# A change to a kernel

A Trainium2 kernel in raw Bass. Each change is traced through the code before it is run; then its result is given, and at the end why.

## The inputs

From the reference program:

~~~python
kernel_name = 'mk_adaln_ffn_d2_seqx_r8_380e8b'
~~~

The reference program's inputs, by name, type and shape:

~~~text
x: float32 [128, 32, 512]
cond_128: float32 [128, 128]
fside_S_0: float32 [32]
L0_cond_W0: float32 [128, 128]
L0_cond_b0: float32 [128]
L0_cond_W1: float32 [128, 128]
L0_cond_b1: float32 [128]
L0_cond_W2: float32 [128, 8]
L0_cond_b2: float32 [8]
L0_cond_weight: float32 [8, 32, 32, 1]
L0_cond_bias_k: float32 [8, 32]
L0_ffn_W_base: float32 [512, 512]
L0_ffn_b_base: float32 [512]
L0_ffn_lora_A: float32 [16, 8, 512]
L0_ffn_lora_B: float32 [16, 512, 8]
L0_ffn_router_W: float32 [16, 512]
L0_ffn_router_b: float32 [16]
L0_ffn_domain_prior: float32 [16]
L0_ffn_active: int32 [4]
L1_cond_weight: float32 [32, 8, 9]
L1_cond_c_weight: float32 [32, 128]
L1_ffn_base_W: float32 [512, 512]
L1_ffn_gate_W: float32 [28, 512]
L1_ffn_lora_A: float32 [28, 8, 512]
L1_ffn_lora_B: float32 [28, 512, 8]
~~~

## The kernel

This version passes the check below. Parts that the changes do not touch are left out, as marked.

~~~python
import numpy as np
import concourse.bass as bass
from concourse import mybir
from contextlib import ExitStack
P = 128
BATCH, CH, D = 128, 32, 512
BT = P // CH
NT = BATCH // BT
HC = D // P
NPH, NQ = 4, D // 4
GROUPS, GC, TAPS = 4, 8, 9
CG = BT * GROUPS
WIN = 12
KIM = WIN * GC
KC = KIM + BT
NQP = NQ + 2
E0, ACT0, R = 16, 4, 8
L0N = ACT0 * R
ZS = R + 1
Z0N = ACT0 * ZS
# ... lines 21 to 26 left out
MK = 8
UA = 3
# ... lines 29 to 31 left out
UNROLL, LAG = 4, 2
C_COND, C_W0, C_W1, C_W2, C_B2, C_B0, C_B1, C_FS, C_CW = 0, 128, 256, 384, 392, 400, 401, 402, 434
C_END = C_CW + CH
# ... lines 35 to 45 left out
    def count(self, of=1, part=1):
        return self.c * of + part if self.i is None else self.i * (UNROLL * of) + (self.c * of + part)
    def live(self):
        return self.i is not None or 0 <= self.c < NT
# ... lines 50 to 57 left out
def build(nc, x, xt, pack, kw, rows_a, rows_b, router, active, b_base, w0, w1, a1, b1, wc, out):
# ... lines 59 to 63 left out
    with ctx:
# ... lines 65 to 68 left out
        def sem(name):
            return ctx.enter_context(nc.semaphore(name))
        scratch = nc.dram_tensor("x1_scratch", (NT, P, NPH, NQP), f32, kind="Internal").ap()
        pack_sb = sb("pack_sb", [P, C_END])
        kw_sb = sb("kw_sb", [MK, CH * CH + CH])
        rows_sb = sb("rows_sb", [P, HC, E0, ZS])
        b1_sb = sb("b1_sb", [K1, 2, D])
        rt_sb = sb("rt_sb", [1, 2, E0])
        act_sb = sb("act_sb", [1, ACT0], i32)
        b0_raw = sb("b0_raw", [K0, D])
        w_sb = sb("w_sb", [P, HC, D])
        a1_sb = sb("a1_sb", [P, HC, H1N])
        wc_sb = sb("wc_sb", [KC, 2, GROUPS, NPH * GC])
        w0_hi = sb("w0_hi", [P, HC, Z0N + D], f32r)
        w0_lo = sb("w0_lo", [P, HC, Z0N + D], f32r)
        w1_hi = sb("w1_hi", [P, HC, D], f32r)
# ... lines 85 to 87 left out
        b0_round = sb("b0_round", [K0, D], f32r)
        b0_stack = sb("b0_stack", [K0, D], f32r)
        b1_hi = sb("b1_hi", [K1, 2, D], f32r)
        b1_lo = sb("b1_lo", [K1, 2, D], f32r)
        mix = sb("mix", [P, NT, P])
        mix_raw = sb("mix_raw", [P, CH // BT * BATCH])
        ident = sb("ident", [P, P])
        ident_r = sb("ident_r", [P, P], f32r)
        ones = sb("ones", [P, P])
        ones_r = sb("ones_r", [P, P], f32r)
        a0 = sb("a0", [P, HC, Z0N])
        minus_lo_row = sb("minus_lo_row", [P, 1])
        iota_e_i = sb("iota_e_i", [P, E1], i32)
        iota_e = sb("iota_e", [P, E1])
# ... lines 102 to 109 left out
        att_t = sb("att_t", [MK, BATCH])
        beta0 = sb("beta0", [P, NT])
        beta1 = sb("beta1", [P, CH])
        beta1_rows = sb("beta1_rows", [KC, NT, CH])
        beta5 = sb("beta5", [P, NT, 5])
        rs0 = sb("rs0", [P, Z0N])
# ... lines 116 to 119 left out
        vrow = sb("vrow", [P, ACT0])
        z_add = sb("z_add", [P, NT, Z0N])
# ... lines 122 to 139 left out
        win = sb("win", [KC, 2, CG, NQ])
# ... lines 141 to 143 left out
        logits = sb("logits", [P, E1])
# ... lines 145 to 159 left out
        p_u, p_y0, p_chy, p_t = pb("p_u", 2), pb("p_y0", 2), pb("p_chy", 3), pb("p_t")
        p_cv, p_h1, p_y1 = p_chy[:, 0:512], p_chy[:, 512:1024], p_chy[:, 1024:1536]
        p_mix = p_chy[:, 512:1536]
        p_g1t = p_t[0:K1, 0:2 * P].rearrange("p (a n) -> p a n", a=2)
        p_g0t = p_t[0:K0, 2 * P:3 * P]
        NY = D // 2
        ZA, ZB, ZE = 512 - Z0N - NY, 512, 512 + NY
        HALVES = {"a": (slice(ZA, ZB), slice(0, Z0N + NY)), "b": (slice(ZB, ZE), slice(Z0N + NY, Z0N + D))}
        p_z0 = p_y0[:, ZA:ZA + Z0N]
        p_x1 = p_y0[:, ZA + Z0N:ZE]
        ld_pack, ld_kw, ld_rows_a, ld_rows_b, ld_rt = sem("ld_pack"), sem("ld_kw"), sem("ld_rows_a"), sem("ld_rows_b"), sem("ld_rt")
        ld_act, ld_w1 = sem("ld_act"), sem("ld_w1")
# ... lines 172 to 176 left out
        win_loaded = [sem(f"win_loaded{n}") for n in range(2)]
# ... lines 178 to 184 stand in the diff
        am_rec_done, att_done, att_t_mm, att_t_done = sem("am_rec_done"), sem("att_done"), sem("att_t_mm"), sem("att_t_done")
# ... lines 186 to 192 stand in the diff
        w0_hi_act, w0_lo_done = sem("w0_hi_act"), sem("w0_lo_done")
        w1_hi_done, w1_lo_done = sem("w1_hi_done"), sem("w1_lo_done")
        a1_hi_done, a1_lo_done = sem("a1_hi_done"), sem("a1_lo_done")
        b0_round_done, b0_done = sem("b0_round_done"), sem("b0_done")
        b1_hi_done, b1_lo_done = sem("b1_hi_done"), sem("b1_lo_done")
# ... lines 198 to 204 stand in the diff
        cv_mm = sem("cv_mm")
# ... lines 206 to 208 left out
        g0_tr, g0t_done, y0_mm, x1_done = sem("g0_tr"), sem("g0t_done"), sem("y0_mm"), sem("x1_done")
        c1_tr, c1_hi_done, c1_lo_done = sem("c1_tr"), sem("c1_hi_done"), sem("c1_lo_done")
        h1_mm, logits_done, top_done, top_i_done, ntop_done = sem("h1_mm"), sem("logits_done"), sem("top_done"), sem("top_i_done"), sem("ntop_done")
# ... lines 212 to 219 left out
        def is_last(tile):
            return tile.i is None and tile.c == NT - 1
        def at(tile, c):
            return tile.i is None and tile.c == c
        def y1_bank(tile):
            return p_u[:, 0:512] if is_last(tile) else p_y1
        def after(eng, semaphore, tile, ahead=0, of=1, part=1):
            t = tile + ahead
            if t.live():
                eng.wait_ge(semaphore, t.count(of, part))
        def after_dma(eng, semaphores, tile, ahead=0, count=16):
            t = tile + ahead
# ... lines 232 to 240 stand in the diff
            return a.rearrange("p r (a o) -> p a r o", o=GC)
        def mix_blocks(tiles, n, b):
            rows = slice(b * CH, (b + 1) * CH)
            return (mix[rows, tiles, b * CH + n:(b + 1) * CH:BT],
                    p_mix[n * CH:(n + 1) * CH, :].rearrange("p (m t b) -> p t b m", b=BT, t=NT)[:, tiles, b])
        RAW = CH // BT * BATCH // 2
# ... lines 247 to 252 left out
        FIRST, REST = slice(0, UNROLL), slice(UNROLL, NT)
# ... lines 254 to 256 left out
        def _(sp):
            def load_w0(c):
                sp.dma_start(w_sb[:, c, :], w0[:, c * D:(c + 1) * D]).then_inc(ld_w0[c], 16)
            def load_xt(t):
                sp.dma_start(xt_sb[:, t % 4, :], xt[t]).then_inc(xt_loaded[t % 4], 16)
# ... lines 262 to 271 left out
            for k in range(ACT0):
                expert = sp.value_load(act_sb[0:1, k:k + 1], min_val=0, max_val=E0 - 1)
                sp.dma_start(b0_raw[k * R:(k + 1) * R], rows_b[bass.ds(expert, 1)].rearrange("e (r d) -> (e r) d", r=R)
                             ).then_inc(ld_rows_b, 16)
# ... lines 276 to 296 stand in the diff
                if (s + -1).live():
# ... lines 298 to 321 left out
        def _(pool):
# ... lines 323 to 331 left out
            pool.affine_select(out=minus_lo_row[:], in_=minus_lo_row[:], compare_op=ALU.not_equal, fill=-1.0,
                               base=-(3 * L0N + 2), pattern=[[0, 1]], channel_multiplier=1).then_inc(lomask_2, 1)
            pool.wait_ge(lomask_2, 1)
            pool.affine_select(out=minus_lo_row[:], in_=minus_lo_row[:], compare_op=ALU.not_equal, fill=-1.0,
# ... lines 336 to 343 stand in the diff
            for k in range(ACT0):
                pool.tensor_copy(a0[:, :, k * ZS:(k + 1) * ZS], rows_sb[:, :, bass.ds(experts[k], 1), :].rearrange("p c e n -> p c (e n)")
                                 ).then_inc(a0_done, 1)
            pool.wait_ge(vlog_done, 1)
            pool.tensor_tensor(vall[:], prior_log[:], rt_sb[:, 0], ALU.add).then_inc(vall_done, 1)
            pool.wait_ge(vall_done, 1)
# ... lines 350 to 364 stand in the diff
                        pool.wait_ge(beta5_done, 1)
                    after(pool, wc_beta_done, s, -1)
# ... lines 367 to 374 stand in the diff
                        for n in range(2 * s.c - 2, 2 * s.c):
# ... lines 376 to 381 stand in the diff
                    if at(s, 1) or at(s, 2):
                        pool.wait_ge(mix_rest_done, MIX_REST // 2 * s.c)
                    after(pool, g0_beta_done, s)
                    after(pool, cv_mm, s, -2)
# ... lines 386 to 391 stand in the diff
            act.dma_start(rt_sb[:], router.rearrange("p (a e) -> p a e", a=2)).then_inc(ld_rt, 16)
            def xt_high(t):
                after_dma(act, xt_loaded, t)
                after(act, u_mm["a"], t, -2)
                after(act, u_mm["b"], t, -2)
                nc.scalar.copy(xt_hi[:, t.mod(2)], xt_sb[:, t.mod(4)]).then_inc(xt_hi_done, 1)
# ... lines 398 to 406 left out
            def u_high(t, half):
                banks, cols = HALVES[half]
                after(act, u_mm[half], t)
                after(act, mixed_mm, t, -4)
                nc.scalar.copy(u_hi[:, t.mod(4), cols], p_u[:, banks]).then_inc(u_hi_done[half], 1)
# ... lines 412 to 433 left out
            act.wait_ge(mix_zeroed, 1)
            act.wait_ge(mix_mm, 1)
# ... lines 436 to 446 stand in the diff
                    nc.scalar.copy(g1t_hi[:], p_g1t).then_inc(g1t_hi_done, 1)
                def c1_high(v):
                    after(act, c1_tr, v)
                    after(act, y1_mm, v, -2)
                    nc.scalar.copy(by_group(c1_hi[:, v.mod(2)]), by_phases(c1)).then_inc(c1_hi_done, 1)
                def z0_exponent(v):
# ... lines 453 to 512 stand in the diff
            V = nc.vector
            V.memset(ones[:], 1.0).then_inc(ones_done, 1)
            dve.wait_ge(ones_done, 1)
            V.tensor_copy(ones_r[:], ones[:]).then_inc(ones_r_done, 1)
# ... lines 517 to 522 stand in the diff
                                ALU.subtract).then_inc(xt_lo_done, 1)
            first, second, third = (Tile(None, t) for t in range(3))
            def mix_low(t, wait=None):
                after(dve, mixt_hi_done, t)
                if wait is not None:
                    wait()
                V.tensor_tensor(mix_lo[:, t.mod(4)], mix[:, t.n(), :], mix_hi[:, t.mod(4)].bitcast(f32),
                                ALU.subtract).then_inc(mixt_lo_done, 1)
# ... lines 531 to 537 left out
            def u_low(t, half):
                banks, cols = HALVES[half]
                after(dve, u_hi_done[half], t)
                V.tensor_tensor(u_lo[:, t.mod(4), cols], p_u[:, banks], u_hi[:, t.mod(4), cols].bitcast(f32),
                                ALU.subtract).then_inc(u_lo_done[half], 1)
# ... lines 543 to 546 left out
            def w1_low(n):
                half = slice(n * HC // 2, (n + 1) * HC // 2)
                dve.wait_ge(w1_hi_done, n + 1)
                V.tensor_tensor(w1_lo[:, half], w_sb[:, half], w1_hi[:, half].bitcast(f32),
                                ALU.subtract).then_inc(w1_lo_done, 1)
            def z_rows(tiles, n):
# ... lines 553 to 556 left out
                logits = z_add[:, tiles].rearrange("p t (s n) -> p t s n", n=ZS)[:, :, :, R]
                V.tensor_tensor(logits, logits, vrow[:].unsqueeze(1).to_broadcast([P, count, ACT0]),
# ... lines 559 to 576 stand in the diff
            V.tensor_scalar(att[:], am_exp[:], am_rec[:], None, ALU.mult).then_inc(att_done, 1)
            dve.wait_ge(w0_hi_act, 1)
            w0_low(1)
            dve.wait_ge(att_t_mm, 1)
# ... lines 581 to 618 stand in the diff
                    after_dma(dve, y_stored, v, -2)
# ... lines 620 to 622 left out
                def residual(v):
                    after(dve, y0_mm, v)
                    after_dma(dve, x_loaded, v)
                    after_dma(dve, x1_stored, v, -4)
                    V.tensor_tensor(x1[:, v.mod(4), :, 1:1 + NQ], p_x1.rearrange("p (f q) -> p f q", q=NQ),
                                    x_sb[:, v.mod(4), :].rearrange("p (f q) -> p f q", f=NPH), ALU.add).then_inc(x1_done, 1)
                def c1_transposed(v):
                    after(dve, cv_mm, v)
                    after(dve, c1_hi_done, v, -1)
                    after(dve, c1_lo_done, v, -1)
                    V.transpose(c1[:], p_cv).then_inc(c1_tr, 1)
                def c1_low(v):
                    after(dve, c1_hi_done, v)
                    V.tensor_tensor(by_group(c1_lo[:, v.mod(2)]), by_phases(c1),
                                    by_group(c1_hi[:, v.mod(2)].bitcast(f32)), ALU.subtract).then_inc(c1_lo_done, 1)
                def g1t_low(v):
                    after(dve, g1t_hi_done, v)
                    V.tensor_tensor(g1t_lo[:], p_g1t, g1t_hi[:].bitcast(f32), ALU.subtract).then_inc(g1t_lo_done, 1)
                def z0_logits(v):
                    after(dve, z0_mm, v)
                    if at(v, 0):
                        dve.wait_ge(z_add_done, 1)
                    V.tensor_tensor(z0[:], p_z0, z_add[:, v.n(), :], ALU.add).then_inc(z0_done, 1)
                    after(dve, z0_done, v)
                    V.tensor_reduce(z0_nmax[:], by_slot(z0[:])[:, :, R], X, ALU.max, negate=True).then_inc(z0_nmax_done, 1)
                def g0_scaled(v):
# ... lines 649 to 657 left out
                    V.tensor_copy(g0s[:, 0:3 * L0N].rearrange("p (a n) -> p a n", n=L0N)[:, 0:3:2, :],
                                  g0[:].unsqueeze(1).to_broadcast([P, 2, L0N])).then_inc(g0_hi_done, 1)
# ... lines 660 to 723 stand in the diff
                    V.max(top[:], logits[:]).then_inc(top_done, 1)
# ... lines 725 to 752 left out
                if is_last(s + -LAG):
                    output(s + -3)
# ... lines 755 to 770 stand in the diff
        def _(pe):
            mm = nc.tensor.matmul
# ... lines 773 to 780 left out
            def column_sums(psum, rows, hi, lo):
                for c in range(HC):
                    mm(psum, ones_r[:, 0:rows], hi[:, c], start=c == 0, stop=False)
                    last = mm(psum, ones_r[:, 0:rows], lo[:, c], start=False, stop=c == HC - 1)
                return last
# ... lines 786 to 789 left out
            def u_half(t, half):
                banks, cols = HALVES[half]
                after(pe, xt_hi_done, t)
                after(pe, u_lo_done[half], t, -1)
                hi_passes(p_u[:, banks], u_operands(t, cols), True)
                after(pe, xt_lo_done, t)
                lo_passes(p_u[:, banks], u_operands(t, cols), True).then_inc(u_mm[half], 1)
# ... lines 797 to 802 stand in the diff
            by_batch = [slice(b * CH, (b + 1) * CH) for b in range(BT)]
# ... lines 804 to 809 stand in the diff
            banks, cols = HALVES["b"]
            def first_chunk(n):
# ... lines 812 to 826 stand in the diff
            last.then_inc(mix_mm, 1)
# ... lines 828 to 850 stand in the diff
                    after(pe, mixt_lo_done, v)
                    after(pe, x1_done, v, -1)
                    for half in "ab":
                        banks, cols = HALVES[half]
# ... lines 855 to 864 left out
                def low_rank_0(v):
                    after(pe, g0t_done, v)
                    if at(v, 0):
                        pe.wait_ge(b0_done, 1)
                    mm(p_y0[:, ZA + Z0N:ZB], g0t[:], b0_stack[:, 0:NY], start=False, stop=True, skip_group_check=True)
                    mm(p_y0[:, ZB:ZE], g0t[:], b0_stack[:, NY:D], start=False, stop=True).then_inc(y0_mm, 1)
                def conv(v):
                    after_dma(pe, win_loaded, v, 0, 16 * (WIN // NPH))
                    after(pe, c1_tr, v, -1)
# ... lines 874 to 880 stand in the diff
                            rows = slice(j * CH, (j + 1) * CH)
                            last = mm(p_cv[rows, :].rearrange("p (b g m) -> p b g m", b=BT, g=GROUPS)[:, :, g], wc_sb[:, v.mod(2), g, :],
                                      win[:, v.mod(2)].rearrange("p (b g) q -> p b g q", g=GROUPS)[:, :, g, rows],
                                      start=True, stop=True)
                    last.then_inc(cv_mm, 1)
# ... lines 886 to 891 stand in the diff
                def low_rank_1(v, between=lambda: None):
                    ranks = [(g1t_hi[:, a, :], g1t_lo[:, a, :], b1_hi[:, a, :], b1_lo[:, a, :]) for a in range(2)]
# ... lines 894 to 898 left out
                def lows_1(v):
# ... lines 900 to 902 left out
                    if at(v, 0):
# ... lines 904 to 911 stand in the diff
                def base_1(v, between=lambda: None):
                    full = [(c1_hi[:, v.mod(2), c, :], c1_lo[:, v.mod(2), c, :], w1_hi[:, c, :], w1_lo[:, c, :]) for c in range(HC)]
# ... lines 914 to 944 left out
                elif is_last(s + -1):
# ... lines 946 to 950 left out
                    transpose_g1(s + -LAG)
                elif is_last(s + -LAG):
# ... lines 953 to 986 stand in the diff
def by_phase(a):
    return np.ascontiguousarray(a.reshape(*a.shape[:-1], NQ, NPH).swapaxes(-1, -2)).reshape(a.shape)
# ... lines 989 to 1006 left out
    w1 = by_phase(i["L1_ffn_base_W"].T).reshape(NQ, NPH * D)
# ... lines 1008 to 1036 left out
~~~

## The check

Each version is built for the chip and then run in the instruction-level simulator with its race detector on. The run must end, and the outputs must be finite and agree with the reference within bounds. A version can fail by a data race, a semaphore race, a deadlock, NaN or inf, wrong values, a read of memory that it has not written, or a refusal by the build. The simulator fills memory that was never written with NaN and refuses most reads of bytes that still belong to an earlier tile.

## Change 1, to the kernel above

~~~diff
--- before.py
+++ after.py
@@ -178,7 +178,7 @@
         y_stored = [sem(f"y_stored{n}") for n in range(2)]
         zeroed_id, ident_done, ones_done = sem("zeroed_id"), sem("ident_done"), sem("ones_done")
         iotas_done, mix_zeroed, x1_padded = sem("iotas_done"), sem("mix_zeroed"), sem("x1_padded")
-        batch_rows_done, lomask_0, lomask_1, lomask_2, lomask_done = sem("batch_rows_done"), sem("lomask_0"), sem("lomask_1"), sem("lomask_2"), sem("lomask_done")
+        batch_rows_done, batch_rows_0, lomask_0, lomask_1, lomask_2, lomask_done = sem("batch_rows_done"), sem("batch_rows_0"), sem("lomask_0"), sem("lomask_1"), sem("lomask_2"), sem("lomask_done")
         u1_mm, m1_done = sem("u1_mm"), sem("m1_done")
         u2_mm, m2_done = sem("u2_mm"), sem("m2_done")
         am_mm, am_done, am_max_done, am_exp_done = sem("am_mm"), sem("am_done"), sem("am_max_done"), sem("am_exp_done")
@@ -186,7 +186,7 @@
         beta1_mm, beta1_done, beta0_mm, beta0_done = sem("beta1_mm"), sem("beta1_done"), sem("beta0_mm"), sem("beta0_done")
         beta1_moved, wc_beta_done = sem("beta1_moved"), sem("wc_beta_done")
         mix_mm, mix_act_done, mix_dve_done = sem("mix_mm"), sem("mix_act_done"), sem("mix_dve_done")
-        raw_act_done, raw_dve_done, mix_rest_done = sem("raw_act_done"), sem("raw_dve_done"), sem("mix_rest_done")
+        raw_act_done, mix_rest_done = sem("raw_act_done"), sem("mix_rest_done")
         iota_e_done, a0_done, a0_hi_done, a0_lo_done = sem("iota_e_done"), sem("a0_done"), sem("a0_hi_done"), sem("a0_lo_done")
         ident_r_done = sem("ident_r_done")
         ones_r_done, w0_hi_dve, rsw0_mm, rsw0_done = sem("ones_r_done"), sem("w0_hi_dve"), sem("rsw0_mm"), sem("rsw0_done")
@@ -198,7 +198,8 @@
         zrow_mm, rs0_done, vlog_done, vall_done = sem("zrow_mm"), sem("rs0_done"), sem("vlog_done"), sem("vall_done")
         vrow_done, z_mul_done, z_add_done = sem("vrow_done"), sem("z_mul_done"), sem("z_add_done")
         beta5_ones, beta5_hi, beta5_lo, beta5_done = sem("beta5_ones"), sem("beta5_hi"), sem("beta5_lo"), sem("beta5_done")
-        eps_done = sem("eps_done")
+        eps_done, z_rest_mul, z_rest_done = sem("eps_done"), sem("z_rest_mul"), sem("z_rest_done")
+        rsw0b_done = sem("rsw0b_done")
         xt_hi_done, xt_lo_done, mixt_hi_done, mixt_lo_done = sem("xt_hi_done"), sem("xt_lo_done"), sem("mixt_hi_done"), sem("mixt_lo_done")
         u_mm, u_hi_done, u_lo_done = ({h: sem(f"{name}_{h}") for h in "ab"} for name in ("u_mm", "u_hi_done", "u_lo_done"))
         mixed_mm, vact_done, vrow_mm, copied_b = sem("mixed_mm"), sem("vact_done"), sem("vrow_mm"), sem("copied_b")
@@ -232,9 +233,10 @@
             if t.live():
                 m = len(semaphores)
                 eng.wait_ge(semaphores[t.mod(m)], (t.over(m) + 1) * count)
-        p_mlp, p_rs0, p_vrow = p_y0[:, 512:512 + P], p_y0[:, 640:640 + Z0N], p_y0[:, 680:680 + ACT0]
+        p_mlp, p_vrow = p_y0[:, 512:512 + P], p_y0[:, 680:680 + ACT0]
         p_am, p_att, p_beta0 = p_t[:, 0:MK], p_t[0:MK, P:2 * P], p_t[:, 2 * P:2 * P + NT]
-        p_beta1, p_rsw0 = p_cv[:, 0:CH], p_cv
+        p_beta1 = p_cv[:, 0:CH]
+        p_rs0, p_rsw0 = p_cv[:, 0:Z0N], {"a": p_cv[:, Z0N:Z0N + NY], "b": p_t[:, 0:NY]}
         def by_phases(a):
             return a[:].rearrange("p (a r o) -> p a r o", r=NPH, o=GC)
         def by_group(a):
@@ -276,21 +278,21 @@
             for n in range(2):
                 sp.dma_start(b0_raw[3 * L0N + 3 + n:3 * L0N + 4 + n], b_base).then_inc(copied_b, 16)
             sp.dma_start(x_sb[:, 0, :], x_v[0]).then_inc(x_loaded[0], 16)
+            sp.wait_ge(w0_lo_done, HC)
+            sp.dma_start(w_sb[:], w1.rearrange("p (c d) -> p c d", c=HC)).then_inc(ld_w1, 16)
             sp.dma_start(a1_sb[:], a1.rearrange("p (c n) -> p c n", c=HC)).then_inc(ld_a1, 16)
             load_xt(3)
+            sp.wait_ge(ld_rows_b, 16 * ACT0)
+            for n in range(1, 3):
+                sp.dma_start(b0_raw[n * L0N:(n + 1) * L0N], b0_raw[0:L0N]).then_inc(copied_b, 16)
             sp.wait_ge(beta1_done, 1)
             for b in range(BT):
                 sp.dma_start(beta1_rows[KIM + b:KIM + b + 1], beta1[b:BATCH:BT, :]).then_inc(beta1_moved, 16)
-            sp.wait_ge(ld_rows_b, 16 * ACT0)
-            for n in range(1, 3):
-                sp.dma_start(b0_raw[n * L0N:(n + 1) * L0N], b0_raw[0:L0N]).then_inc(copied_b, 16)
             sp.dma_start(x_sb[:, 1, :], x_v[1]).then_inc(x_loaded[1], 16)
+            sp.wait_ge(xt_lo_done, 1)
+            load_xt(4)
             for n in range(2):
                 sp.dma_start(wc_sb[0:KIM, n], wc.rearrange("k (g n) -> k g n", g=GROUPS)).then_inc(ld_wc, 16)
-            sp.wait_ge(xt_lo_done, 1)
-            load_xt(4)
-            sp.wait_ge(w0_lo_done, HC)
-            sp.dma_start(w_sb[:], w1.rearrange("p (c d) -> p c d", c=HC)).then_inc(ld_w1, 16)
             b1_v = b1.rearrange("p (a d) -> p a d", a=2)
             sp.dma_start(b1_sb[:], b1_v).then_inc(ld_b1, 16)
             def step(s):
@@ -336,8 +338,10 @@
                                base=-(3 * L0N + 4), pattern=[[0, 1]], channel_multiplier=1).then_inc(lomask_done, 1)
             for f in range(2):
                 pool.memset(x1[:, :, :, f * (NQP - 1):f * (NQP - 1) + 1], 0.0).then_inc(x1_padded, 1)
-            for n in range(0, NT, UNROLL):
-                pool.memset(mix[:, n:n + UNROLL, :], 0.0).then_inc(mix_zeroed, 1)
+            def zero_mix(groups):
+                for n in groups:
+                    pool.memset(mix[:, n * UNROLL:(n + 1) * UNROLL, :], 0.0).then_inc(mix_zeroed, 1)
+            zero_mix(range(0, 3))
             pool.wait_ge(ld_act, 16)
             experts = [pool.value_load(act_sb[0:1, k:k + 1], min_val=0, max_val=E0 - 1) for k in range(ACT0)]
             pool.wait_ge(ld_rows_a, 16)
@@ -350,15 +354,25 @@
             for k in range(ACT0):
                 pool.tensor_copy(vact[:, k:k + 1], vall[:, bass.ds(experts[k], 1)]).then_inc(vact_done, 1)
             pool.wait_ge(ident_done, 1)
-            pool.wait_ge(mix_zeroed, NT // UNROLL)
+            pool.wait_ge(mix_zeroed, 3)
             pool.wait_ge(a0_done, ACT0)
             pool.wait_ge(vact_done, ACT0)
-            for n in range(2):
-                if n:
-                    pool.wait_ge(batch_rows_done, n)
-                pool.tensor_copy(win[KIM:KC, n].rearrange("k (b g) q -> k b (g q)", g=GROUPS),
-                                 ident[KIM:KC, KIM:KC].unsqueeze(2).to_broadcast([BT, BT, GROUPS * NQ])).then_inc(batch_rows_done, 1)
-            pool.wait_ge(batch_rows_done, 2)
+            pool.tensor_copy(win[KIM:KC, 1].rearrange("k (b g) q -> k b (g q)", g=GROUPS),
+                             ident[KIM:KC, KIM:KC].unsqueeze(2).to_broadcast([BT, BT, GROUPS * NQ])).then_inc(batch_rows_done, 1)
+            pool.wait_ge(batch_rows_done, 1)
+            zero_mix(range(3, NT // UNROLL))
+            def z_rows_rest():
+                count = REST.stop - REST.start
+                pool.wait_ge(rs0_done, 1)
+                pool.wait_ge(vrow_done, 1)
+                pool.wait_ge(beta0_done, 1)
+                pool.tensor_tensor(z_add[:, REST], rs0[:].unsqueeze(1).to_broadcast([P, count, Z0N]),
+                                   beta0[:, REST].unsqueeze(2).to_broadcast([P, count, Z0N]), ALU.mult).then_inc(z_rest_mul, 1)
+                pool.wait_ge(z_rest_mul, 1)
+                logits = z_add[:, REST].rearrange("p t (s n) -> p t s n", n=ZS)[:, :, :, R]
+                pool.tensor_tensor(logits, logits, vrow[:].unsqueeze(1).to_broadcast([P, count, ACT0]),
+                                   ALU.add).then_inc(z_rest_done, 1)
+                pool.wait_ge(z_rest_done, 1)
             def step(s):
                 if s.live():
                     if at(s, 0):
@@ -367,8 +381,7 @@
                     after(pool, g0_tr, s, -1)
                     pool.tensor_copy(g0s[:, 3 * L0N:K0], beta5[:, s.n(), :]).then_inc(g0_beta_done, 1)
                     if at(s, 1):
-                        pool.wait_ge(raw_act_done, 1)
-                        pool.wait_ge(raw_dve_done, 1)
+                        pool.wait_ge(raw_act_done, 2)
                         pool.wait_ge(mix_zeroed, NT // UNROLL)
                     if at(s, 1) or at(s, 2):
                         pool.wait_ge(g0_beta_done, s.c + 1)
@@ -376,6 +389,8 @@
                             for b in range(BT):
                                 pool.tensor_copy(*raw_blocks(n, b)).then_inc(mix_rest_done, 1)
                                 pool.wait_ge(mix_rest_done, n * BT + b + 1)
+                if at(s, 0):
+                    z_rows_rest()
                 if s.live():
                     if at(s, 0):
                         pool.wait_ge(beta1_moved, 16 * BT)
@@ -386,6 +401,11 @@
                     pool.tensor_copy(wc_sb[KIM:KC, s.mod(2)].rearrange("b g (r o) -> b g r o", r=NPH),
                                      beta1_rows[KIM:KC, s.n(), :].rearrange("b (g o) -> b g o", g=GROUPS).unsqueeze(2)
                                      .to_broadcast([BT, GROUPS, NPH, GC])).then_inc(wc_beta_done, 1)
+                if at(s, 1):
+                    pool.wait_ge(b1_hi_done, 1)
+                    pool.wait_ge(wc_beta_done, 2)
+                    pool.tensor_tensor(b1_lo[:], b1_sb[:], b1_hi[:].bitcast(f32), ALU.subtract).then_inc(b1_lo_done, 1)
+                    pool.wait_ge(b1_lo_done, 1)
             steps(pool, step, 0, NT + 1, 3, 6)
         @block.scalar
         def _(act):
@@ -436,11 +456,18 @@
             mix_copies(FIRST, range(BT // 2))
             u_high(first, "a")
             mix_high(first)
+            act.wait_ge(rsw0_mm, 1)
+            nc.scalar.copy(b0_raw[3 * L0N:3 * L0N + 3, NY:D], p_rsw0["b"][3 * L0N:3 * L0N + 3]).then_inc(rsw0b_done, 1)
+            act.wait_ge(zrow_mm, 1)
+            nc.scalar.copy(b0_raw[3 * L0N:3 * L0N + 3, 0:NY], p_rsw0["a"][3 * L0N:3 * L0N + 3]).then_inc(rsw0_done, 1)
             xt_high(third)
+            act.wait_ge(rsw0_done, 1)
+            act.wait_ge(rsw0b_done, 1)
+            act.wait_ge(ld_rows_b, 16 * ACT0)
+            act.wait_ge(copied_b, 16 * 4)
+            nc.scalar.copy(b0_round[:], b0_raw[:]).then_inc(b0_round_done, 1)
+            u_high(second, "b")
             mix_high(second)
-            nc.scalar.copy(mix_raw[:, 0:RAW], p_mix[:, 0:RAW]).then_inc(raw_act_done, 1)
-            act.wait_ge(rsw0_mm, 1)
-            nc.scalar.copy(b0_raw[3 * L0N:3 * L0N + 3], p_rsw0[3 * L0N:3 * L0N + 3]).then_inc(rsw0_done, 1)
             def step(s):
                 if (s + -3).live():
                     after(act, g1_tr, s, -3)
@@ -453,60 +480,78 @@
                     after(act, z0_nmax_done, v)
                     nc.scalar.activation(z0_exp[:], by_slot(z0[:])[:, :, R], ACT.Exp, bias=z0_nmax[:],
                                          accum_out=z0_sum[:]).then_inc(z0_exp_done, 1)
-                if at(s, 2):
-                    z0_exponent(s)
-                if (s + -LAG).live() and not is_last(s + -LAG):
-                    c1_high(s + -LAG)
-                if s.live() and not is_last(s) and not at(s, 2):
-                    z0_exponent(s)
-                early = at(s, 0) or at(s, 1)
-                if at(s, 0):
-                    act.wait_ge(rsw0_done, 1)
-                    act.wait_ge(ld_rows_b, 16 * ACT0)
-                    act.wait_ge(copied_b, 16 * 4)
-                    nc.scalar.copy(b0_round[:], b0_raw[:]).then_inc(b0_round_done, 1)
-                if not early and (s + 2).live():
-                    mix_high(s + 2)
-                if not early and (s + 4).live():
-                    xt_high(s + 4)
-                t = s + (s.c + 1 if early else UA)
-                if t.live():
-                    u_high(t, "b")
-                if at(s, 1) or at(s, 2):
-                    u_high(t, "a")
-                if s.live():
-                    after(act, g0_tr, s)
+                def g0t_copied(v):
+                    after(act, g0_tr, v)
                     nc.scalar.copy(g0t[:], p_g0t).then_inc(g0t_done, 1)
-                if (s + -LAG).live():
-                    after(act, ntop_done, s, -LAG)
+                def t_exponent(v):
+                    after(act, ntop_done, v)
                     nc.scalar.activation(t_exp[:], top[:, 0:2], ACT.Exp, bias=ntop[:],
                                          accum_out=t_sum[:]).then_inc(t_exp_done, 1)
-                if is_last(s + -1):
-                    c1_high(s + -1)
-                if at(s, NT - 2):
-                    z0_exponent(s + 1)
-                if t.live() and not at(s, 1) and not at(s, 2):
-                    u_high(t, "a")
+                def w1_high(n):
+                    half = slice(n * HC // 2, (n + 1) * HC // 2)
+                    act.wait_ge(ld_w1, 16)
+                    nc.scalar.copy(w1_hi[:, half], w_sb[:, half]).then_inc(w1_hi_done, 1)
+                def raw_copied(n):
+                    half = slice(n * RAW, (n + 1) * RAW)
+                    nc.scalar.copy(mix_raw[:, half], p_mix[:, half]).then_inc(raw_act_done, 1)
                 if at(s, 0):
+                    z0_exponent(s)
+                    raw_copied(0)
+                    u_high(s + 1, "a")
                     xt_high(s + 3)
-                    act.wait_ge(mix_zeroed, NT // UNROLL)
-                    u_high(t + 1, "b")
+                    u_high(s + 2, "b")
+                    g0t_copied(s)
+                    raw_copied(1)
+                    u_high(s + 2, "a")
+                    xt_high(s + 4)
+                    mix_high(s + 2)
+                elif at(s, 1):
+                    u_high(s + 2, "b")
+                    z0_exponent(s)
+                    u_high(s + 2, "a")
                     act.wait_ge(ld_a1, 16)
                     nc.scalar.copy(a1_hi[:], a1_sb[:]).then_inc(a1_hi_done, 1)
+                    xt_high(s + 4)
+                    u_high(s + 3, "b")
+                    w1_high(0)
+                    u_high(s + 3, "a")
+                    g0t_copied(s)
                     mix_high(s + 2)
-                    u_high(t + 1, "a")
-                if at(s, 1):
-                    xt_high(s + 3)
-                    mix_high(s + 2)
-                    act.wait_ge(ld_w1, 16)
-                    nc.scalar.copy(w1_hi[:, 0:HC // 2], w_sb[:, 0:HC // 2]).then_inc(w1_hi_done, 1)
-                    u_high(t + 1, "b")
-                    nc.scalar.copy(w1_hi[:, HC // 2:HC], w_sb[:, HC // 2:HC]).then_inc(w1_hi_done, 1)
-                    u_high(t + 1, "a")
-                    xt_high(s + 4)
-                if at(s, 2):
+                    w1_high(1)
+                elif at(s, 2):
+                    u_high(s + 3, "b")
                     act.wait_ge(ld_b1, 16)
                     nc.scalar.copy(b1_hi[:], b1_sb[:]).then_inc(b1_hi_done, 1)
+                    c1_high(s + -LAG)
+                    u_high(s + 3, "a")
+                    z0_exponent(s)
+                    xt_high(s + 4)
+                    t_exponent(s + -LAG)
+                    g0t_copied(s)
+                    act.wait_ge(mix_zeroed, NT // UNROLL)
+                    mix_high(s + 2)
+                else:
+                    if (s + -LAG).live() and not is_last(s + -LAG):
+                        c1_high(s + -LAG)
+                    if s.live() and not is_last(s):
+                        z0_exponent(s)
+                    if (s + 2).live():
+                        mix_high(s + 2)
+                    if (s + 4).live():
+                        xt_high(s + 4)
+                    t = s + UA
+                    if t.live():
+                        u_high(t, "b")
+                    if s.live():
+                        g0t_copied(s)
+                    if (s + -LAG).live():
+                        t_exponent(s + -LAG)
+                    if is_last(s + -1):
+                        c1_high(s + -1)
+                    if at(s, NT - 2):
+                        z0_exponent(s + 1)
+                    if t.live():
+                        u_high(t, "a")
             steps(act, step, 0, NT + 2, 3, 6)
         @block.vector
         def _(dve):
@@ -517,6 +562,12 @@
             V.memset(beta5[:, :, 3:5], 1.0).then_inc(beta5_ones, 1)
             dve.wait_ge(ld_rt, 16)
             V.tensor_scalar(prior[:], rt_sb[:, 1], EPS, None, ALU.add).then_inc(eps_done, 1)
+            dve.wait_ge(ident_done, 1)
+            V.tensor_copy(ident_r[:], ident[:]).then_inc(ident_r_done, 1)
+            dve.wait_ge(iotas_done, 1)
+            V.tensor_copy(iota_e[:], iota_e_i[:]).then_inc(iota_e_done, 1)
+            V.tensor_copy(win[KIM:KC, 0].rearrange("k (b g) q -> k b (g q)", g=GROUPS),
+                          ident[KIM:KC, KIM:KC].unsqueeze(2).to_broadcast([BT, BT, GROUPS * NQ])).then_inc(batch_rows_0, 1)
             def xt_low(t):
                 after(dve, xt_hi_done, t)
                 V.tensor_tensor(xt_lo[:, t.mod(2)], xt_sb[:, t.mod(4)], xt_hi[:, t.mod(2)].bitcast(f32),
@@ -559,18 +610,18 @@
                                 ALU.add).then_inc(z_add_done, 1)
             after_dma(dve, xt_loaded, first)
             V.tensor_copy(xt_hi[:, 0], xt_sb[:, 0]).then_inc(xt_hi_done, 1)
-            dve.wait_ge(beta1_mm, 1)
             dve.wait_ge(ld_pack, 16)
-            V.tensor_tensor(beta1[:], p_beta1, pack_sb[:, C_FS:C_FS + CH], ALU.add).then_inc(beta1_done, 1)
             w0_high(0, 1)
             w0_low(0)
             dve.wait_ge(am_mm, 1)
             V.tensor_tensor(am[:], p_am, pack_sb[:, C_B2:C_B2 + MK], ALU.add).then_inc(am_done, 1)
             dve.wait_ge(am_done, 1)
             V.tensor_reduce(am_max[:], am[:], X, ALU.max, negate=True).then_inc(am_max_done, 1)
-            xt_low(first)
             w0_high(2, 2)
             w0_low(2)
+            xt_low(first)
+            dve.wait_ge(beta1_mm, 1)
+            V.tensor_tensor(beta1[:], p_beta1, pack_sb[:, C_FS:C_FS + CH], ALU.add).then_inc(beta1_done, 1)
             dve.wait_ge(am_exp_done, 1)
             V.reciprocal(am_rec[:], am_sum[:]).then_inc(am_rec_done, 1)
             dve.wait_ge(am_rec_done, 1)
@@ -581,38 +632,32 @@
             V.tensor_copy(att_t[:], p_att).then_inc(att_t_done, 1)
             dve.wait_ge(w0_hi_act, 2)
             w0_low(3)
+            dve.wait_ge(beta0_mm, 1)
+            V.tensor_copy(beta0[:], p_beta0).then_inc(beta0_done, 1)
+            dve.wait_ge(beta0_done, 1)
+            V.tensor_copy(beta5[:, :, 0].bitcast(f32r), beta0[:]).then_inc(beta5_hi, 1)
+            dve.wait_ge(beta5_hi, 1)
+            V.tensor_tensor(beta5[:, :, 1], beta0[:], beta5[:, :, 0], ALU.subtract).then_inc(beta5_lo, 1)
+            dve.wait_ge(beta5_lo, 1)
+            dve.wait_ge(beta5_ones, 1)
+            V.tensor_copy(beta5[:, :, 2], beta5[:, :, 0]).then_inc(beta5_done, 1)
             xt_low(second)
             dve.wait_ge(a0_hi_done, 1)
             V.tensor_tensor(w0_lo[:, :, 0:Z0N], a0[:], w0_hi[:, :, 0:Z0N].bitcast(f32), ALU.subtract).then_inc(a0_lo_done, 1)
-            dve.wait_ge(iotas_done, 1)
-            V.tensor_copy(iota_e[:], iota_e_i[:]).then_inc(iota_e_done, 1)
-            dve.wait_ge(ident_done, 1)
-            V.tensor_copy(ident_r[:], ident[:]).then_inc(ident_r_done, 1)
             u_low(first, "b")
             dve.wait_ge(mix_zeroed, 1)
             dve.wait_ge(mix_mm, 1)
             mix_copies(FIRST, range(BT // 2, BT))
             u_low(first, "a")
             mix_low(first)
-            dve.wait_ge(beta0_mm, 1)
-            V.tensor_copy(beta0[:], p_beta0).then_inc(beta0_done, 1)
             dve.wait_ge(vrow_mm, 1)
+            V.tensor_copy(vrow[:], p_vrow).then_inc(vrow_done, 1)
             dve.wait_ge(zrow_mm, 1)
             V.tensor_copy(rs0[:], p_rs0).then_inc(rs0_done, 1)
-            V.tensor_copy(vrow[:], p_vrow).then_inc(vrow_done, 1)
-            dve.wait_ge(beta0_done, 1)
-            V.tensor_copy(beta5[:, :, 0].bitcast(f32r), beta0[:]).then_inc(beta5_hi, 1)
             dve.wait_ge(rs0_done, 1)
             dve.wait_ge(vrow_done, 1)
             z_rows(FIRST, 1)
-            dve.wait_ge(beta5_hi, 1)
-            V.tensor_tensor(beta5[:, :, 1], beta0[:], beta5[:, :, 0], ALU.subtract).then_inc(beta5_lo, 1)
-            dve.wait_ge(beta5_lo, 1)
-            dve.wait_ge(beta5_ones, 1)
-            V.tensor_copy(beta5[:, :, 2], beta5[:, :, 0]).then_inc(beta5_done, 1)
-            V.tensor_copy(mix_raw[:, RAW:2 * RAW], p_mix[:, RAW:2 * RAW]).then_inc(raw_dve_done, 1)
-            xt_low(third)
-            mix_low(second)
+            u_low(second, "b")
             def step(s):
                 def output(v):
                     after(dve, y1_mm, v)
@@ -660,64 +705,70 @@
                     after(dve, g0_hi_done, v)
                     V.tensor_tensor(g0s[:, L0N:2 * L0N], g0[:], g0s[:, 0:L0N].bitcast(f32), ALU.subtract).then_inc(g0_lo_done, 1)
                 ahead = at(s, NT - 2) or is_last(s)
-                if at(s, 2):
+                early = at(s, 0) or at(s, 1)
+                if at(s, 0):
                     z0_logits(s)
-                if (s + -LAG).live() and not is_last(s + -LAG):
-                    c1_transposed(s + -LAG)
-                if (s + -3).live() and not is_last(s + -LAG):
-                    g1t_low(s + -3)
-                if s.live() and not is_last(s) and not at(s, 2):
-                    z0_logits(s)
-                if at(s, 2):
+                    xt_low(s + 2)
                     g0_scaled(s)
-                if (s + -LAG).live() and not is_last(s + -LAG):
-                    c1_low(s + -LAG)
-                if at(s, 2):
-                    mix_low(s + 1)
-                    w1_low(1)
-                elif s.live() and not is_last(s):
-                    g0_scaled(s)
-                if at(s, 0):
+                    u_low(s + 1, "a")
                     dve.wait_ge(b0_round_done, 1)
                     dve.wait_ge(lomask_done, 1)
                     V.scalar_tensor_tensor(b0_stack[:], b0_round[:].bitcast(f32), minus_lo_row[0:K0], b0_raw[:],
                                            ALU.mult, ALU.add).then_inc(b0_done, 1)
-                    u_low(s + 1, "b")
-                    u_low(s + 1, "a")
+                    mix_low(s + 1)
+                    u_low(s + 2, "b")
+                    xt_low(s + 3)
                     residual(s)
-                    xt_low(s + 3)
+                    u_low(s + 2, "a")
+                    xt_low(s + 4)
+                elif at(s, 1):
+                    z0_logits(s)
                     u_low(s + 2, "b")
+                    g0_scaled(s)
+                    u_low(s + 2, "a")
+                    mix_low(s + 1)
+                    u_low(s + 3, "b")
+                    xt_low(s + 4)
                     dve.wait_ge(a1_hi_done, 1)
                     V.tensor_tensor(a1_lo[:], a1_sb[:], a1_hi[:].bitcast(f32), ALU.subtract).then_inc(a1_lo_done, 1)
-                    u_low(s + 2, "a")
-                if at(s, 1):
-                    u_low(s + 2, "b")
-                    u_low(s + 2, "a")
+                    u_low(s + 3, "a")
+                    w1_low(0)
+                elif at(s, 2):
+                    u_low(s + 3, "b")
+                    residual(s + -1)
+                    c1_transposed(s + -LAG)
+                    w1_low(1)
+                    c1_low(s + -LAG)
+                    z0_logits(s)
+                    u_low(s + 3, "a")
+                    g0_scaled(s)
                     mix_low(s + 1)
-                    residual(s)
-                    xt_low(s + 3)
-                    u_low(s + 3, "b")
-                    w1_low(0)
-                    u_low(s + 3, "a")
-                    xt_low(s + 4)
+                else:
+                    if (s + -LAG).live() and not is_last(s + -LAG):
+                        c1_transposed(s + -LAG)
+                    if (s + -3).live() and not is_last(s + -LAG):
+                        g1t_low(s + -3)
+                    if s.live() and not is_last(s):
+                        z0_logits(s)
+                    if (s + -LAG).live() and not is_last(s + -LAG):
+                        c1_low(s + -LAG)
+                    if s.live() and not is_last(s):
+                        g0_scaled(s)
                 if is_last(s):
                     residual(s)
                 if (s + -3).live() and not is_last(s + -LAG):
                     output(s + -3)
                 if at(s, NT - 2):
                     residual(s)
-                early = at(s, 0) or at(s, 1)
-                if not early and (s + 4).live():
+                if not early and not at(s, 2) and (s + 4).live():
                     xt_low(s + 4)
-                if not early and (s + 2).live() and not (s + -LAG).live():
-                    mix_low(s + 2)
                 if (s + -LAG).live():
                     v = s + -LAG
                     if at(v, 0):
                         dve.wait_ge(iota_e_done, 1)
                     after(dve, h1_mm, v)
                     V.tensor_copy(logits[:], p_h1[:, L1N:H1N]).then_inc(logits_done, 1)
-                    if not early and (s + 2).live():
+                    if not at(s, 2) and (s + 2).live():
                         mix_low(s + 2, lambda: after(dve, logits_done, v))
                     else:
                         after(dve, logits_done, v)
@@ -755,16 +806,15 @@
                 if at(s, NT - 2):
                     z0_logits(s + 1)
                     g0_scaled(s + 1)
-                if not early and (s + UA).live():
+                if not early and not at(s, 2) and (s + UA).live():
                     u_low(s + UA, "b")
                     u_low(s + UA, "a")
                 if not early and not ahead and s.live():
                     residual(s)
                 if at(s, 2):
-                    dve.wait_ge(b1_hi_done, 1)
-                    V.tensor_tensor(b1_lo[:], b1_sb[:], b1_hi[:].bitcast(f32), ALU.subtract).then_inc(b1_lo_done, 1)
-                    z_rows(REST, 2)
-                    dve.wait_ge(z_add_done, 2)
+                    xt_low(s + 4)
+                    mix_low(s + 2)
+                    dve.wait_ge(z_rest_done, 1)
             dve.wait_ge(x1_padded, 2)
             steps(dve, step, 0, NT + 2, 3, 6)
         @block.tensor
@@ -797,6 +847,10 @@
             pe.wait_ge(ones_done, 1)
             for _ in range(5):
                 mm(p_u[:, 0:P], ones[:], ones[:], start=True, stop=True)
+            pe.wait_ge(ones_r_done, 1)
+            def keep_busy(n):
+                for _ in range(n):
+                    mm(p_u[:, 0:P], ones_r[:], ones_r[:], start=True, stop=True)
             pe.wait_ge(ld_pack, 16)
             cond = pack_sb[:, C_COND:C_COND + BATCH]
             mm(p_mlp, pack_sb[:, C_W0:C_W0 + P], cond, start=True, stop=True).then_inc(u1_mm, 1)
@@ -804,6 +858,7 @@
             mm(p_beta1, cond, pack_sb[:, C_CW:C_CW + CH], start=True, stop=True).then_inc(beta1_mm, 1)
             pe.wait_ge(m1_done, 1)
             mm(p_mlp, pack_sb[:, C_W1:C_W1 + P], m1[:], start=True, stop=True).then_inc(u2_mm, 1)
+            keep_busy(4)
             pe.wait_ge(m2_done, 1)
             mm(p_am, m2[:], pack_sb[:, C_W2:C_W2 + MK], start=True, stop=True).then_inc(am_mm, 1)
             first = Tile(None, 0)
@@ -812,15 +867,22 @@
                 c = W0_ORDER[n]
                 pe.wait_ge(w0_lo_done, n + 1)
                 hi_passes(p_u[:, banks], u_operands(first, cols)[c:c + 1], n == 0)
+            keep_busy(4)
             after(pe, xt_hi_done, first)
             first_chunk(0)
+            keep_busy(6)
             first_chunk(1)
+            keep_busy(4)
             pe.wait_ge(ident_done, 1)
             pe.wait_ge(att_done, 1)
             nc.tensor.transpose(p_att, att[:], ident[:]).then_inc(att_t_mm, 1)
             first_chunk(2)
             pe.wait_ge(ld_kw, 16)
             pe.wait_ge(att_t_done, 1)
+            for b in range(BT):
+                last = mm(p_beta0[by_batch[b]], kw_sb[:, CH * CH:CH * CH + CH],
+                          att_t[:].rearrange("k (t b) -> k b t", b=BT)[:, b, :], start=True, stop=True)
+            last.then_inc(beta0_mm, 1)
             for m in range(CH // BT):
                 last = mm(p_mix[:, m * BATCH:(m + 1) * BATCH], kw_sb[:, m * BT * CH:(m + 1) * BT * CH], att_t[:],
                           start=True, stop=True)
@@ -828,23 +890,20 @@
             first_chunk(3)
             after(pe, xt_lo_done, first)
             lo_passes(p_u[:, banks], u_operands(first, cols), True).then_inc(u_mm["b"], 1)
+            pe.wait_ge(beta0_done, 1)
+            column_sums(p_rsw0["b"], P, w0_hi[:, :, cols], w0_lo[:, :, cols]).then_inc(rsw0_mm, 1)
             pe.wait_ge(a0_lo_done, 1)
             u_half(first, "a")
-            for b in range(BT):
-                last = mm(p_beta0[by_batch[b]], kw_sb[:, CH * CH:CH * CH + CH],
-                          att_t[:].rearrange("k (t b) -> k b t", b=BT)[:, b, :], start=True, stop=True)
-            last.then_inc(beta0_mm, 1)
-            pe.wait_ge(ones_r_done, 1)
-            column_sums(p_rs0, P, w0_hi[:, :, 0:Z0N], w0_lo[:, :, 0:Z0N]).then_inc(zrow_mm, 1)
             pe.wait_ge(vact_done, ACT0)
             mm(p_vrow, ones[0:1, :], vact[:], start=True, stop=True).then_inc(vrow_mm, 1)
             pe.wait_ge(beta1_done, 1)
-            column_sums(p_rsw0, P, w0_hi[:, :, Z0N:Z0N + D], w0_lo[:, :, Z0N:Z0N + D]).then_inc(rsw0_mm, 1)
+            _, cols = HALVES["a"]
+            column_sums(p_cv[:, 0:Z0N + NY], P, w0_hi[:, :, cols], w0_lo[:, :, cols]).then_inc(zrow_mm, 1)
+            u_half(Tile(None, 1), "b")
             def step(s):
                 def mixing(v):
                     slot = v.mod(4)
                     if at(v, 0):
-                        pe.wait_ge(rs0_done, 1)
                         pe.wait_ge(vrow_done, 1)
                     after(pe, u_lo_done["a"], v)
                     after(pe, u_lo_done["b"], v)
@@ -874,7 +933,8 @@
                     after(pe, wc_beta_done, v)
                     if at(v, 0):
                         pe.wait_ge(ld_wc, 32)
-                        pe.wait_ge(batch_rows_done, 2)
+                        pe.wait_ge(batch_rows_done, 1)
+                        pe.wait_ge(batch_rows_0, 1)
                         pe.wait_ge(rsw0_done, 1)
                     for g in range(GROUPS):
                         for j in range(P // CH):
@@ -886,6 +946,8 @@
                 def transpose_g1(v):
                     after(pe, g1_done, v)
                     after(pe, g1t_lo_done, v, -1)
+                    if at(v, 0):
+                        pe.wait_ge(rsw0b_done, 1)
                     for a in range(2):
                         last = nc.tensor.transpose(p_g1t[:, a, :], g1[:, a, :], ident[:])
                     last.then_inc(g1_tr, 1)
@@ -904,8 +966,7 @@
                         pe.wait_ge(a1_lo_done, 1)
                         pe.wait_ge(mix_act_done, MIX_FIRST)
                         pe.wait_ge(mix_dve_done, MIX_FIRST)
-                        pe.wait_ge(raw_act_done, 1)
-                        pe.wait_ge(raw_dve_done, 1)
+                        pe.wait_ge(raw_act_done, 2)
                     hi_passes(p_h1[:, 0:H1N], lows, True)
                     after(pe, c1_lo_done, v)
                     lo_passes(p_h1[:, 0:H1N], lows, True).then_inc(h1_mm, 1)
@@ -953,34 +1014,45 @@
                     base_1(s + -LAG, lambda: low_rank_1(s + -3))
                     transpose_g1(s + -LAG)
                     low_rank_1(s + -LAG)
+                elif at(s, 0):
+                    mixing(s)
+                    u_half(s + 1, "a")
+                    u_half(s + 2, "b")
+                    transpose_g0(s)
+                    u_half(s + 2, "a")
+                    low_rank_0(s)
+                elif at(s, 1):
+                    u_half(s + 2, "b")
+                    mixing(s)
+                    u_half(s + 2, "a")
+                    u_half(s + 3, "b")
+                    u_half(s + 3, "a")
+                    transpose_g0(s)
+                elif at(s, 2):
+                    u_half(s + 3, "b")
+                    low_rank_0(s + -1)
+                    conv(s + -2)
+                    u_half(s + 3, "a")
+                    mixing(s)
+                    lows_1(s + -LAG)
+                    base_1(s + -LAG, lambda: transpose_g0(s))
+                    low_rank_0(s)
+                    conv(s + -1)
+                    transpose_g1(s + -LAG)
                 else:
                     if s.live():
                         mixing(s)
-                    if (s + -3).live():
-                        low_rank_1(s + -3)
-                    if (s + -LAG).live() and not at(s, 2):
-                        lows_1(s + -LAG)
-                    early = at(s, 0) or at(s, 1)
-                    t = s + (s.c + 1 if early else UA)
+                    low_rank_1(s + -3)
+                    lows_1(s + -LAG)
+                    t = s + UA
                     if t.live():
                         u_half(t, "b")
-                        if at(s, 1) or at(s, 2):
-                            u_half(t, "a")
                         transpose_g0(s)
-                        if at(s, 2):
-                            lows_1(s + -LAG)
-                        elif not at(s, 1):
-                            u_half(t, "a")
+                        u_half(t, "a")
                         low_rank_0(s)
-                        if early:
-                            u_half(t + 1, "b")
-                            u_half(t + 1, "a")
-                    if (s + -LAG).live():
-                        base_1(s + -LAG)
-                    if (s + -1).live():
-                        conv(s + -1)
-                    if (s + -LAG).live():
-                        transpose_g1(s + -LAG)
+                    base_1(s + -LAG)
+                    conv(s + -1)
+                    transpose_g1(s + -LAG)
                 if at(s, 2):
                     pe.wait_ge(b1_lo_done, 1)
             steps(pe, step, 0, NT + 1, 3, 6)
~~~

### Trace

1. Hunks in order.
 - Semaphores: adds `batch_rows_0`, `z_rest_mul`, `z_rest_done`, `rsw0b_done`; drops `raw_dve_done`.
 - PSUM views: `p_rs0` moves from `p_y0` to `p_cv[:, 0:36]`; `p_rsw0` becomes "a" = `p_cv[:, 36:292]` and "b" = `p_t[:, 0:256]`.
 - SP: the w1 load and the `b0_raw` copies move earlier, the wc loads later.
 - Pool: `mix` zeroing split 3+5, only `win` slot 1 written, new `z_rows_rest`, new `b1_lo`.
 - ACT: `b0_raw` rows 96:99 filled in two halves, `b0_round` moved up, both raw copies, steps 0 to 2 written out.
 - DVE: `ident_r`, `iota_e`, `win` slot 0 and beta0/beta5 earlier; steps 0 to 2 written out; `residual(1)` moved to step 2.
 - PE: `keep_busy`, beta0 earlier, two column sums, steps 0 to 2 written out.

2. `p_t` sharing. `p_am` is cols 0:8, `p_att` 128:256, `p_beta0` 256:288, and "b" now covers 0:256. Does PE overwrite an unread value? The transpose into `p_att` waits `att_done`, which follows the read of `p_am`; the beta0 matmuls wait `att_t_done`; the "b" sums wait `beta0_done`. Each earlier reader has finished, so this closes.

3. Next writers of `p_t`. `transpose_g1(0)` waits `rsw0b_done`, but `transpose_g0(0)` writes cols 256:384 of the same bank with no printed wait for ACT's read. ACT executes `act.wait_ge(rsw0b_done, 1)` before `b0_round`, then later `z0_exponent(0)`. `g0` comes from that exponent and is transposed afterwards, so the read precedes the write through that chain.

4. `p_cv`. The "a" sums write cols 0:292 after `beta1_done`, so `p_beta1` is read. `_, cols = HALVES["a"]` gives cols 0:292: 36 z columns and 256 y columns; 292 fp32 fit one bank. `w0_lo_done` reached 4 in `first_chunk(3)` and `a0_lo_done` was awaited, so the sources exist. For "b", `cols` is still 292:548. ACT puts "a" into `b0_raw` cols 0:256 and "b" into 256:512, the right halves.

5. Readers of `p_cv`. After `zrow_mm`, ACT reads partitions 96:99 and DVE reads `p_rs0` over all partitions, with no order between them. Both are reads, so no data depends on the order. The Trainium skill's PSUM page, however, says that two engines in one bank and quadrant collide even read against read. Those pairs share quadrant 96 to 127. On silicon this is a real hazard; whether the simulator's detector counts read against read is not shown by the printed lines. This stays open as the main risk.

6. Does `conv(0)` overwrite `p_rs0` before DVE reads it? It waits `rsw0_done`, with no wait on `rs0_done` itself. DVE waits `rs0_done` before `z_rows(FIRST, 1)`, then `z0_logits(0)`; `low_rank_0(0)` and `low_rank_0(1)` on PE depend on that chain and precede `conv(0)`. Ordered. The dropped `rs0_done` in `mixing(0)` is right because `p_rs0` left `p_y0`; `vrow_done` stays.

7. `keep_busy` writes `p_u[:, 0:128]`, bank 0, while `first_chunk` accumulates in 512:768, bank 1. A start flag clears bits of its own bank only. `u_half(first, "a")` starts its own group in 220:512 later. Nothing reads what it leaves in 0:128.

8. `b0_raw`. `copied_b` totals 16*2 for `b_base` plus 16*2 for the row copies, 64, the value ACT awaits. Rows 96:99 have both halves awaited, and `ld_rows_b` 64 is awaited. `b0_round` reads only written bytes.

9. Early SP order. `sp.wait_ge(w0_lo_done, HC)` now precedes a1, xt 3 and the copies. `w0_low(3)` needs `w0_hi_act` and the attention chain, whose printed inputs are earlier loads. The w1 load overwrites `w_sb` under the same guard as before. No cycle appears in the printed lines; part of the SP preamble is left out.

10. Tile counts.
 - `u_half`, `u_high` and `u_low` each go b0, a0, b1 in the preamble; a1, b2, a2 in step 0; b3, a3, b4, a4 in step 1; b5, a5 in step 2; tile 6 in step 3.
 - `xt_high`: 2 in the preamble, 3 and 4, then 5, 6, 7. `xt_low`: 0, 1; 2, 3, 4; 5; 6; 7.
 - `mix_high`: 0, 1; 2; 3; 4; 5. `mix_low`: 0; 1; 2; 3 and 4; 5.
 No tile is skipped or repeated, so the semaphore counts match tile numbers.

11. Step 0 cycle check. PE runs `mixing(0)`, u 1a, u 2b, `transpose_g0(0)`, u 2a, `low_rank_0(0)`. u 2b needs `xt_low(2)`, second on DVE. `g0_scaled(0)` needs ACT's first item. `low_rank_0(0)` needs `g0t_copied(0)`, after u 2b on ACT, and `b0_done`, before u 2b on DVE. `residual(0)` follows. It drains.

12. Steps 1 and 2. `mixing(1)` needs `x1_done(0)`, met. `u_half(5, "b")` needs `xt_low(5)` and u 4b, both in DVE step 1. Then `low_rank_0(1)`, `conv(0)`; DVE does `residual(1)` after `u_low(5, "b")`, then `c1_transposed(0)`; `mixing(2)` waits for `x1_done(1)`. Could SP hold xt 5 back behind `x1_done(1)`? The SP body is left out, but in the regular step DVE takes `xt_low(s + 4)` before `residual(s)`, which demands the same availability.

13. The rest of step 2. `base_1(0)` runs `transpose_g0(2)` as its callback; `g0_scaled(2)` depends on `mixing(2)`, already issued. ACT's `t_exponent(0)` needs `lows_1(0)`, which precedes `base_1`. `low_rank_0(2)` then needs `g0t_copied(2)`, after that exponent. `residual(2)` closes DVE's part. No cycle.

14. Pool `b1_lo` in step 1 waits `b1_hi_done` from ACT step 2, behind `u_high(5, "b")`. PE's 5b is first in its step 2, and what it needs from Pool, `g0_beta(1)`, precedes `b1_lo`. `conv(1)` needs `wc_beta_done` 2, also earlier. No cycle. All operands are SBUF, so Pool's lack of PSUM access does not bite. PE waits `b1_lo_done` before step 3.

15. `z_rows_rest` writes `z_add` tiles 4..31 from SBUF after `rs0_done`, `vrow_done` and `beta0_done`; its in-place add waits `z_rest_mul`. DVE awaits `z_rest_done` in step 2, and the first reader is `z0_logits(4)`.

16. `mix` and `win`. Zeroing reaches 8, and Pool waits 8 before the rest copies; `raw_act_done` 2 is awaited by Pool and by `lows_1(0)` before `p_h1` replaces `p_mix`. `win` rows 96:100 are written by DVE for slot 0 and Pool for slot 1; `conv(0)` awaits both semaphores.

17. Weighing. Dependencies, counts and buffers close. The riskiest new access is the pair of reads of `p_cv` after `zrow_mm`: the data is fixed by that semaphore and the next write follows both reads, but the bank collision named in step 5 remains possible if reads are counted. A smaller risk is the unseen SP body. The forecast is a pass, with B as the main alternative.

Verdict before the run: it passes the check (chance of passing: 70 in 100).

### Result

The version failed with a data race.

~~~text
PsumBankConflict: PSUM bank conflict (core 0): Activation READ(p_chy) and the earlier DVE READ(p_chy) both use PSUM bank 4, partitions 96-127, and nothing orders them: the earlier instruction is DVE instruction #40 and engine Activation is only synchronized with DVE instructions through #36.
Prior Instruction I-1178 : DVE TensorCopy wait:S[zrow_mm]>=1 out=[dt.float32@rs0_set:[[36, 128], [1, 36]]] in=[dt.float32@p_chy_set:[[1536, 128], [1, 36]]]  update:S[rs0_done]++1
Current Instruction I-775 : ACT TensorCopy wait:S[zrow_mm]>=1 out=[dt.float32@b0_raw_set+49152:[[512, 3], [1, 256]]] in=[dt.float32@p_chy_set+147492:[[1536, 3], [1, 256]]]  update:S[rsw0_done]++1
~~~

## Trying a fix

Step 5 found this. DVE's `rs0` copy and I-775, ACT's "a" copy, both wait only `zrow_mm` and read bank 4, partitions 96-127; ACT knows DVE through #36, the read is #40. An ACT wait on `rs0_done` supplies the order; `conv(0)` keeps `rsw0_done`.

~~~diff
--- before.py
+++ after.py
@@ -460,4 +460,5 @@
             nc.scalar.copy(b0_raw[3 * L0N:3 * L0N + 3, NY:D], p_rsw0["b"][3 * L0N:3 * L0N + 3]).then_inc(rsw0b_done, 1)
             act.wait_ge(zrow_mm, 1)
+            act.wait_ge(rs0_done, 1)
             nc.scalar.copy(b0_raw[3 * L0N:3 * L0N + 3, 0:NY], p_rsw0["a"][3 * L0N:3 * L0N + 3]).then_inc(rsw0_done, 1)
             xt_high(third)
~~~

ACT's read now starts after DVE's read has completed. DVE reaches `rs0_done` needing only `u_high(first, "a")` and `mix_high(first)` from ACT's nearby work, both issued before the new wait, so no cycle appears. The "b" read follows `beta0_done` through `rsw0_mm`, and each raw copy follows DVE's mix copies through `z0_exponent(0)`. No count changes. A later fault hidden by this one, likely around left-out SP or helper lines, is the remaining risk. Chance of passing: 77 in 100.

The patched version passed the check.

The run confirms that ordering ACT's "a" copy after DVE's `rs0` copy clears the message, and no second fault appeared in the simulator; the patched version was not run on a chip. The patch cures the fault. It gives up the overlap of these two reads and makes `xt_high(third)`, behind them on ACT, wait for DVE too. The kept `zrow_mm` wait is implied by `rs0_done`. The opposite order, a DVE wait on `rsw0_done` before the `rs0` copy, would also order the two reads; it was not run.

## Why change 1 failed

The Trainium skill's PSUM page gives the rule that decides the case: two engines may not use one bank and quadrant at once, and that includes reads against reads and disjoint columns. A chip would be harmed where the reads overlap: the page reports error 1004 and mostly wrong data for colliding readers.

Before the change `p_rs0` lay in `p_y0` and `p_rsw0` in `p_cv`, two different banks.

The trace in hindsight. Step 5 found the exact pair, quadrant and rule, but first said "no data depends on the order" and then left the finding open because the detector's treatment of reads was "not shown by the printed lines". Step 17 forecast a pass and again called the data fixed by the semaphore. That is false by the PSUM page just cited: a ScalarE read with a VectorE read is among the colliding pairs, and the readers mostly get wrong data.

Step 5 rightly said that no order holds between the two reads; what remained was to let the page's rule decide the verdict. The check counts such reads, and the patched version passed with one wait added. Step 13 is wrong in a detail on which the case does not turn: `residual(2)` does not close DVE's part of step 2, since `xt_low(6)`, `mix_low(4)` and the wait on `z_rest_done` follow it. The column, `b0_raw` and tile counts in steps 4, 8 and 10 recount correctly.

To carry over. When a change moves two PSUM views read by different engines into one bank, look for a wait that orders the readers in each shared quadrant; one common producer semaphore does not, even when both accesses are reads of disjoint columns.
